# Reordering of the VectorE work inside the attention slots: the low half of the transposed probabilities runs one step later, and the key split becomes two calls

A Trainium2 kernel in raw Bass, reviewed for correctness before it was run.

## The reference

~~~python
import numpy as np
import jax
import jax.numpy as jnp
def _softmax(x, axis=-1):
    return jax.nn.softmax(x, axis=axis)
def _gelu(x):
    return jax.nn.gelu(x, approximate=True)
def _silu(x):
    return jax.nn.silu(x)
def _sigmoid(x):
    return jax.nn.sigmoid(x)
def _layernorm(x, axis=-1, eps=1e-05):
    m = jnp.mean(x, axis=axis, keepdims=True)
    v = jnp.var(x, axis=axis, keepdims=True)
    return (x - m) / jnp.sqrt(v + eps)
def _scatter_add(tgt, idx, src, axis=0):
    return tgt.at[idx].add(src)
def _segment_sum(src, seg, n):
    return jax.ops.segment_sum(src, seg, n)
kernel_name = 'mk_sandwich_d1_jaxref_r4_185ccd'
def setup_inputs(seed: int=0):
    np.random.seed(seed)
    _w = jnp.asarray
    def _L0_attn_setup():
        import jax, jax.numpy as jnp
        import numpy as np
        EMBED = 1024
        HEADS = 16
        HEAD_DIM = EMBED // HEADS
        ROT = 64
        B, S = (1, 512)
        MASK_VAL = -1000000000.0
        def _rotate_every_two(x):
            r = jnp.stack((x[..., 1::2], x[..., ::2]), axis=-1)
            return r.reshape(x.shape)
        def _fixed_pos_embedding(seq_len, rot_dim):
            inv_freq = 1.0 / 10000.0 ** (jnp.arange(0, rot_dim, 2, dtype=jnp.float32) / rot_dim)
            t = jnp.arange(seq_len, dtype=jnp.float32)
            sinusoid = jnp.einsum('i,j->ij', t, inv_freq)
            return (jnp.sin(sinusoid), jnp.cos(sinusoid))
        def _apply_rotary(x, sin, cos):
            sin = jnp.repeat(sin[None, :, None, :], 2, axis=3)
            cos = jnp.repeat(cos[None, :, None, :], 2, axis=3)
            return x * cos + _rotate_every_two(x) * sin
        key = jax.random.key(seed)
        ks = jax.random.split(key, 5)
        sc = 0.02
        return {'hidden_states': jax.random.normal(ks[0], (B, S, EMBED), jnp.float32), 'Wq': jax.random.normal(ks[1], (EMBED, EMBED), jnp.float32) * sc, 'Wk': jax.random.normal(ks[2], (EMBED, EMBED), jnp.float32) * sc, 'Wv': jax.random.normal(ks[3], (EMBED, EMBED), jnp.float32) * sc, 'Wo': jax.random.normal(ks[4], (EMBED, EMBED), jnp.float32) * sc}
    _L0_attn_in = _L0_attn_setup()
    def _L0_ffn_setup():
        import jax, jax.numpy as jnp
        import numpy as np
        ALPHA = 32
        R = 16
        SCALING = ALPHA / R
        key = jax.random.key(seed)
        k1, k2, k3, k4 = jax.random.split(key, 4)
        B_, S, D = (4, 512, 1024)
        H, r, O = (8, R, 1024)
        x = jax.random.normal(k1, (B_, S, D), dtype=jnp.float32)
        A = jax.random.normal(k2, (H, r, D), dtype=jnp.float32) * 0.02
        Bm = jax.random.normal(k3, (H, O, r), dtype=jnp.float32) * 0.02
        Wr = jax.random.normal(k4, (H, D), dtype=jnp.float32) * 0.02
        br = jnp.zeros((H,), dtype=jnp.float32)
        return {'x': x, 'A': A, 'B': Bm, 'Wr': Wr, 'br': br}
    _L0_ffn_in = _L0_ffn_setup()
    _d = {'L0_attn_hidden_states': _L0_attn_in['hidden_states'], 'L0_attn_Wq': _L0_attn_in['Wq'], 'L0_attn_Wk': _L0_attn_in['Wk'], 'L0_attn_Wv': _L0_attn_in['Wv'], 'L0_attn_Wo': _L0_attn_in['Wo'], 'L0_ffn_A': _L0_ffn_in['A'], 'L0_ffn_B': _L0_ffn_in['B'], 'L0_ffn_Wr': _L0_ffn_in['Wr'], 'L0_ffn_br': _L0_ffn_in['br']}
    _x0 = _d['L0_attn_hidden_states']
    _d['L0_attn_hidden_states'] = jax.random.normal(jax.random.fold_in(jax.random.key(seed), 1), (4, 512, 1024), dtype=_x0.dtype)
    del _x0
    return _d
def reference(L0_attn_hidden_states, L0_attn_Wq, L0_attn_Wk, L0_attn_Wv, L0_attn_Wo, L0_ffn_A, L0_ffn_B, L0_ffn_Wr, L0_ffn_br):
    def _L0_attn_ref(hidden_states, Wq, Wk, Wv, Wo):
        import jax, jax.numpy as jnp
        import numpy as np
        EMBED = 1024
        HEADS = 16
        HEAD_DIM = EMBED // HEADS
        ROT = 64
        B, S = (1, 512)
        MASK_VAL = -1000000000.0
        def _rotate_every_two(x):
            r = jnp.stack((x[..., 1::2], x[..., ::2]), axis=-1)
            return r.reshape(x.shape)
        def _fixed_pos_embedding(seq_len, rot_dim):
            inv_freq = 1.0 / 10000.0 ** (jnp.arange(0, rot_dim, 2, dtype=jnp.float32) / rot_dim)
            t = jnp.arange(seq_len, dtype=jnp.float32)
            sinusoid = jnp.einsum('i,j->ij', t, inv_freq)
            return (jnp.sin(sinusoid), jnp.cos(sinusoid))
        def _apply_rotary(x, sin, cos):
            sin = jnp.repeat(sin[None, :, None, :], 2, axis=3)
            cos = jnp.repeat(cos[None, :, None, :], 2, axis=3)
            return x * cos + _rotate_every_two(x) * sin
        b, s, e = hidden_states.shape
        q = (hidden_states @ Wq).reshape(b, s, HEADS, HEAD_DIM)
        k = (hidden_states @ Wk).reshape(b, s, HEADS, HEAD_DIM)
        v = (hidden_states @ Wv).reshape(b, s, HEADS, HEAD_DIM)
        sin, cos = _fixed_pos_embedding(s, ROT)
        q = jnp.concatenate([_apply_rotary(q[..., :ROT], sin, cos), q[..., ROT:]], axis=-1)
        k = jnp.concatenate([_apply_rotary(k[..., :ROT], sin, cos), k[..., ROT:]], axis=-1)
        q = q.transpose(0, 2, 1, 3)
        k = k.transpose(0, 2, 1, 3)
        v = v.transpose(0, 2, 1, 3)
        logits = jnp.einsum('bhqd,bhkd->bhqk', q, k)
        causal = jnp.tril(jnp.ones((s, s), dtype=bool))[None, None]
        logits = jnp.where(causal, logits, MASK_VAL)
        logits = logits / jnp.sqrt(jnp.float32(HEAD_DIM))
        attn = jax.nn.softmax(logits, axis=-1)
        out = jnp.einsum('bhqk,bhkd->bhqd', attn, v)
        out = out.transpose(0, 2, 1, 3).reshape(b, s, e)
        return out @ Wo
    def _L0_ffn_ref(x, A, B, Wr, br):
        import jax, jax.numpy as jnp
        import numpy as np
        ALPHA = 32
        R = 16
        SCALING = ALPHA / R
        H = A.shape[0]
        router_logits = jnp.einsum('bsd,hd->bsh', x, Wr) + br
        scores = H * jax.nn.softmax(router_logits, axis=-1)
        low = jnp.einsum('bsd,hrd->bshr', x, A)
        out = jnp.einsum('bshr,hor,bsh->bso', low, B, scores)
        return SCALING * out
    x = L0_attn_hidden_states
    x = x + _layernorm(_L0_attn_ref(_layernorm(x, axis=-1), L0_attn_Wq, L0_attn_Wk, L0_attn_Wv, L0_attn_Wo), axis=-1)
    x = x + _layernorm(_L0_ffn_ref(_layernorm(x, axis=-1), L0_ffn_A, L0_ffn_B, L0_ffn_Wr, L0_ffn_br), axis=-1)
    return x
_drawn_inputs = setup_inputs
def setup_inputs(seed=0):
    import zlib
    import numpy as np
    out = dict(_drawn_inputs(seed))
    spreads = {'L0_ffn_br': (0.0, 0.1)}
    factors = {}
    for name, (base, spread) in spreads.items():
        noise = np.random.default_rng([zlib.crc32(name.encode()), seed]).standard_normal(out[name].shape)
        drawn = base * np.exp(spread * noise) if base else spread * noise
        out[name] = jnp.asarray(drawn.astype(out[name].dtype))
    for name, factor in factors.items():
        out[name] = (out[name] * factor).astype(out[name].dtype)
    return out
~~~

## The kernel before

This version passed the check below.

Parts that the change does not touch are left out, as marked.

~~~python
from contextlib import ExitStack
import concourse.bass as bass
from concourse import mybir
F32 = mybir.dt.float32
F32R = mybir.dt.float32r
ALU = mybir.AluOpType
ACT = mybir.ActivationFunctionType
AX = mybir.AxisListType
P = 128
EMBED = 1024
SEQ = 512
BATCHES = 4
HEADS = 16
DH = EMBED // HEADS
TOKENS = BATCHES * SEQ
KC = EMBED // P
PAIRS = HEADS // 2
QT = SEQ // P
STEPS = 2 * QT
HALVES = 2
UNITS = PAIRS * BATCHES
UPH = UNITS // HALVES
GROUP_MM = 3 * KC
MM_STEP = 3 * GROUP_MM // STEPS
TILES = TOKENS // P
EXPERTS = 8
RANK = 16
HR = EXPERTS * RANK
LOGITS = EXPERTS
WLT = 384
LN_STEPS = 5
ARW = HR + LOGITS
SCORE_SCALE = float(EXPERTS) * (32.0 / RANK)
EPS = 1e-5
MASKED = -1e30
SOFT = 0.5 * DH ** -0.5
CHUNKS = 8
Y_FIRST = (((0, 0), (0, 1), (0, 2)), ((0, 3), (0, 4)), ((1, 0), (1, 1)), ((1, 2), (1, 3)), ((1, 4), (0, 5)),
           ((1, 5),), ((0, 6), (1, 6)), ((0, 7), (1, 7)))
Y_SECOND = ((0, 1), (2, 3, 4), (5, 6, 7))
WO_EARLY = UPH - 2
WO_SLOT = STEPS * (UNITS - 2)
WO_AT = {STEPS * WO_EARLY + 4: 0} | {WO_SLOT + s: c for s, c in ((4, 1), (9, 2), (10, 3), (12, 4), (13, 5), (16, 6), (17, 7))}
WO_POOL_AT = {STEPS * WO_EARLY + 6: 0} | {WO_SLOT + s: c for s, c in ((6, 1), (9, 2), (10, 3), (13, 4), (16, 5), (17, 6), (18, 7))}
EARLY = TILES // 2
AHEAD = EARLY // 2
PART = KC // 2
HOLD_AT = (4, 7)
X_BANKS = (4, 5, 6, 7, 2, 3)
def sandwich_kernel(nc, x, wqkv, wo, ar, bt, br, cos, sin, scratch, out):
    with ExitStack() as ctx:
        def sb(stack, name, shape, dt=F32):
            return stack.enter_context(nc.sbuf_tensor(name, shape, dt))
        def sem(name):
            return ctx.enter_context(nc.semaphore(name))
        bank = [ctx.enter_context(nc.psum_tensor(f"bank{i}", [P, 512], F32)) for i in range(8)]
# ... lines 57 to 75 left out
        xT_hold = [nc.dram_tensor(f"xT_hold_{n}", (P, KC, 2 * SEQ), F32, kind="Internal").ap() for n in ("hi", "lo")]
# ... lines 77 to 111 left out
        mask = sb(sB, "mask", [P, SEQ])
        v_hl = sb(sB, "v_hl", [P, 2, QT, 2, 2 * DH], F32R)
        raw = sb(sB, "raw", [P, SEQ])
        sign = sb(sB, "sign", [P, 1])
# ... lines 116 to 120 left out
        rinv = sb(sB, "rinv", [P, 4])
        o_low = sb(sB, "o_low", [DH, SEQ])
        o_sum = sb(sB, "o_sum", [DH, 2, SEQ])
        low_masked = sb(sB, "low_masked", [P, P])
        hold_hi = xin[:, 1, :].rearrange("p (c t) -> p c t", c=KC)
# ... lines 126 to 247 left out
        def late(count, first):
            return not isinstance(count, int) or count >= first
        def real(u):
            return not isinstance(u, int) or 0 <= u < UNITS
        def trailing(u, s, lag):
            at = s - lag
# ... lines 254 to 263 left out
        def x_chunks(u, s):
            return ([], [0, 1], [], [2, 3], [4, 5], [6, 7], [], [])[s] if isinstance(u, int) and u == 0 else []
        def prepares(u, ahead):
            return u == 1 if isinstance(u, int) and u < 2 else ahead and not (isinstance(u, int) and u == 2 * AHEAD + 1)
        def ahead_tile(u):
            return u + EARLY - 2
        def x_buffer(n):
            if not isinstance(n, int) or n >= EARLY:
                return xin[:, 0, :], x_in[0], 16 * (n - EARLY // 2 - 1)
            if n % 4 in (2, 3):
# ... lines 274 to 296 left out
        def half(k):
            return slice(512 * k, 512 * k + 512)
        def x2_bank(t, k):
            if isinstance(t, int) and t == 0 and k == 1:
# ... lines 301 to 308 left out
        def tiled(t):
            return not isinstance(t, int) or 0 <= t < TILES
        def ln_first(t):
            return TILES + 3 * t - 1 if late(t, 2) else TILES + 2 * t
# ... lines 313 to 317 left out
        def _(sp):
            def load_x(n):
                if not isinstance(n, int) or n >= EARLY:
                    sp.wait_ge(normed, n)
                elif n >= 4:
# ... lines 323 to 343 left out
            def store_o(u, pair, b, half, h):
                if real(u):
                    sp.wait_ge(osum_done, 2 * u + h + 1)
                    batch = 2 * half + b
# ... lines 348 to 380 left out
            def slot(pair, b, half, ahead=False):
                u = 2 * pair + b + UPH * half
                crossing = isinstance(pair, int) and pair == 0
                stored = (PAIRS - 1, half - 1) if crossing else (pair - 1, half)
                more = b == 0 and not (isinstance(u, int) and u >= UNITS - 2)
                n = pair + PAIRS * half + 1
                nxt = (pair + 1) % PAIRS if isinstance(pair, int) else pair + 1
                if isinstance(u, int) and u in (UPH - 1, UPH):
                    load_xT(u - UPH + 1)
                if prepares(u, ahead):
                    load_x(ahead_tile(u) + 1)
                if more:
                    load_w(0, n, nxt)
# ... lines 394 to 425 left out
                if ahead:
                    hold_x(ahead_tile(u), x_count(u, half, ahead))
            run_slots(sp, slot)
            sp.wait_ge(pv_done, HEADS * BATCHES)
            for h in range(2):
                sp.wait_ge(o_out[h], 16 * UNITS)
            def turn(t, i):
                more = tiled(t + 2) and not (isinstance(t, int) and t >= TILES - 2)
                if more and late(t, 2):
                    load_oT(t + 2, i)
# ... lines 436 to 458 left out
        def _(pool):
# ... lines 460 to 468 left out
            def divide(u, s):
                a, q, g = trailing(u, s, 1)
                if real(a):
                    pool.wait_ge(inv_done, g + 1)
                    pool.sem_inc(gate_pool, 1)
# ... lines 474 to 494 left out
            def slot(pair, b, half, ahead=False):
                u = 2 * pair + b + UPH * half
                n = pair + PAIRS * half
                for s in range(STEPS):
                    divide(u, s)
                    if s == 1 and b == 0 and real(u) and late(n, 1):
                        w_low(2, n)
                    if b == 1 and not (isinstance(u, int) and u >= UNITS - 1):
                        if s in (2, 5):
                            w_pairs(s // 5, n + 1)
# ... lines 505 to 540 left out
            def turn(t, i):
                if not final(t):
                    oT_low(t + 1, 1 - i)
                mixed(t - 2, i)
# ... lines 545 to 557 left out
        def _(act):
# ... lines 559 to 588 left out
            def exponent(u, s):
                a, q, g = trailing(u, s, 1)
                if real(a):
                    n = P * (q % QT + 1)
                    act.wait_ge(neg_done, g + 1)
# ... lines 594 to 596 left out
            def pt_high(u, s):
                a, q, g = trailing(u, s, 3)
                if real(a):
                    i, h = q % QT, q // QT
                    act.wait_ge(t_done, g + 1)
# ... lines 602 to 606 left out
            def q_high(u, b):
# ... lines 608 to 610 left out
                for h in range(2):
                    own = slice(DH * h, DH * h + DH)
                    act.activation(q_hl[own, b, h, :], rot[own, :], ACT.Copy).then_inc(qk_hi_done, 1)
            def k_high(u, b, h):
                own = slice(DH * h, DH * h + DH)
                act.wait_ge(rot_done, 2 * u + 2)
                act.activation(k_hh[own, b, h, :], rot[own, :], ACT.Copy).then_inc(qk_hi_done, 1)
            def v_raw(u, b):
                act.wait_ge(grp_done, 3 * u + 3)
                act.activation(raw[:, :], grp_ps[b][:, :], ACT.Copy).then_inc(v_read, 1)
            def v_high(u, b, fill):
                act.wait_ge(tr_done, fill + 1)
                if late(u, 2):
                    act.wait_ge(pv_done, 2 * (u - 1))
                act.activation(v_hl[:, b, :, :, 0:DH].rearrange("p j h d -> p (j h) d"),
                               tr_ps[:, :].rearrange("p (j d) -> p j d", d=DH), ACT.Copy).then_inc(v_hi_done, 1)
            def o_lower(a, h):
                n = 2 * a + h
                act.wait_ge(pv_done, n + 1)
                if late(n, 1):
                    act.wait_ge(osum_done, n)
                act.activation(o_low[:, :], o_ps[DH:2 * DH, :], ACT.Copy).then_inc(olow_done, 1)
            def first_slot():
                x_chunk(1, 0)
# ... lines 635 to 644 left out
            def slot(pair, b, half, ahead=False):
# ... lines 646 to 651 left out
                for s in range(STEPS):
                    exponent(u, s)
                    if s == 0 and real(u - 1):
                        v_raw(u - 1, 1 - b)
                    if s == 2 and real(u - 1):
                        v_high(u - 1, 1 - b, fill)
                    if prepares(u, ahead) and s == 6:
                        ln_start(ahead_tile(u) + 1)
                    pt_high(u, s)
                    if s == 1 and real(u - 2):
                        o_lower(u - 2, 0)
                    if s == 5 and real(u - 2) and not (isinstance(u, int) and u > UNITS):
                        o_lower(u - 2, 1)
                    if real(u):
                        if s == 0 and b == 0 and late(n, 1):
                            w_high(2, n)
                        if s == 3:
                            q_high(u, b)
                        if s == 6:
                            k_high(u, b, 0)
                            k_high(u, b, 1)
                        if b == 1 and not (isinstance(u, int) and u == UNITS - 1):
                            if s == 6:
                                w_high(1, n + 1)
                    if ahead and s in HOLD_AT:
                        hold_chunk(u, HOLD_AT.index(s), fill)
                    if b == 1 and s == 4 and not (isinstance(u, int) and u >= UNITS - 1):
                        w_high(0, n + 1)
                    if prepares(u, ahead) and s == 7:
                        if ahead:
                            act.wait_ge(tr_done, fill + 3)
                        x_normal(ahead_tile(u) + 1)
                    if isinstance(u, int) and u == UNITS - 1 and s in (3, 6):
                        act.wait_ge(grp_done, 3 * u + s // 3)
# ... lines 686 to 770 left out
            def turn(t, i):
                ln_start(ln_first(t - 1))
                if not final(t):
                    oT_high(t + 1, 1 - i, 8 * (t + i) + 16)
                logits_exp(t - 2)
# ... lines 776 to 787 left out
                    wlT_high(t - 1)
            x2T_high(0, 0)
            x2T_high(0, 1)
            for t in range(2, 6):
                turn(t, t % 2)
            with act.Fori(6, TILES - 2, 2) as t:
                turn(t, 0)
                turn(t + 1, 1)
            for t in range(TILES - 2, TILES):
                turn(t, t % 2)
            last, before = TILES - 1, TILES - 2
            ln_start(ln_first(last))
            x2T_high(last, 0)
            x2T_high(last, 1)
            ln_start(ln_second(last))
            for k, written in enumerate((x1_half, x1_done)):
                act.wait_ge(written, TILES)
                act.activation(x1_shifted[:, half(k)], x1_last[:, half(k)], ACT.Identity, bias=nm1[:, 1:2], scale=1.0
                               ).then_inc(last_z, 1)
            logits_exp(last)
            wlT_high(last)
            ln_start(ln_third(before))
            mixture(before, 0)
            ln_start(ln_third(last))
            mixture(last, 1)
            act.wait_ge(last_shift, 1)
            act.dma_start(out[last * P:TILES * P, half(1)], res[:, 1, half(1)]).then_inc(out_out[1], 16)
        @block.vector
        def _(dve):
            def ln_stats(src):
                dve.bn_stats(stats[:, 0, :], src[0]).then_inc(ln_stat, 1)
                dve.bn_stats(stats[:, 1, :], src[1]).then_inc(ln_stat, 1)
            def ln_variance(n):
                dve.wait_ge(ln_stat, 3 * n + 2)
                dve.sem_inc(gate_dve, 1)
                dve.bn_aggr(mv[:, :], stats[:, :, :].rearrange("p a b -> p (a b)")).then_inc(ln_stat, 1)
                dve.wait_ge(ln_stat, 3 * n + 3)
                dve.tensor_scalar(hv[:, :], mv[:, 1:2], EPS, -0.5, ALU.add, ALU.mult).then_inc(ln_dve, 1)
            def ln_scale(n, over=rstd, shift=nmr, read_by=None):
                dve.wait_ge(ln_act, 2 * n + 2)
                dve.wait_ge(ln_dve, LN_STEPS * n + 1)
                dve.tensor_scalar(rr[:, :], r0[:, :], hv[:, 0:1], r0[:, 0:1], ALU.mult, ALU.mult).then_inc(ln_dve, 1)
                dve.tensor_scalar(nm0[:, :], mv[:, 0:1], r0[:, 0:1], -1.0, ALU.mult, ALU.mult).then_inc(ln_dve, 1)
                if read_by is not None:
                    dve.wait_ge(normed, read_by)
                dve.wait_ge(ln_dve, LN_STEPS * n + 2)
                dve.tensor_scalar(over[:, :], rr[:, :], 1.5, r0[:, 0:1], ALU.add, ALU.mult).then_inc(ln_dve, 1)
                dve.wait_ge(ln_dve, LN_STEPS * n + 3)
                dve.tensor_scalar(shift[:, 0:1], rr[:, :], 1.5, nm0[:, 0:1], ALU.add, ALU.mult).then_inc(ln_dve, 1)
            def x_scale(n):
                ln_scale(n, rstd, nmr, n if late(n, 1) else None)
            def x_stats(n):
                tile, loaded, count = x_buffer(n)
                dve.wait_ge(loaded, count)
                ln_stats([tile[:, 0:512], tile[:, 512:1024]])
            def x_half(n, k):
                tile, loaded, count = x_buffer(n)
                dve.wait_ge(loaded, count)
                dve.bn_stats(stats[:, k, :], tile[:, 512 * k:512 * k + 512]).then_inc(ln_stat, 1)
            def x_variance(n):
                x_stats(n)
                ln_variance(n)
            def x_chunk(batch, c):
                dve.wait_ge(tr_hi, x_fill(batch, c) + 1)
                at = (slice(None), batch % 2, slice(4 * (c % 2), 4 * (c % 2) + 4),
                      slice(P * (c // 2), P * (c // 2) + P))
                dve.tensor_tensor(xT_lo[at], x_bank(batch, c)[:, :].rearrange("p (c t) -> p c t", c=4),
                                  xT_hi[at].bitcast(F32), ALU.subtract).then_inc(tr_lo, 1)
            def hold_chunk(u, c, half, ahead):
                dve.wait_ge(tr_hi, x_count(u, half, ahead) + c + 1)
                if c == 0:
                    dve.wait_ge(held, 32 * (u - 1))
                at = (slice(None), slice(PART * c, PART * c + PART), slice(None))
                dve.tensor_tensor(hold_lo[at].bitcast(F32R), tr_ps[:, :].rearrange("p (c t) -> p c t", c=PART),
                                  hold_hi[at], ALU.subtract).then_inc(tr_lo, 1)
            def negate(u, s):
                a, q, g = trailing(u, s, 1)
                if real(a):
                    n = P * (q % QT + 1)
                    dve.wait_ge(s_done, g + 1)
                    if late(g, 4):
                        dve.wait_ge(t_done, g - 3)
                    dve.sem_inc(gate_dve, 1)
                    added = mask[:, SEQ - n:SEQ]
                    if q % QT == 0:
                        added = low_masked[:, :]
                        dve.tensor_tensor(added, sc_ps[0][:, P:2 * P], mask[:, SEQ - P:SEQ], ALU.add).then_inc(low_added, 1)
                        dve.wait_ge(low_added, 2 * a + q // QT + 1)
                        dve.sem_inc(gate_dve, 1)
                    dve.tensor_tensor_reduce(prob[:, q % 4, 0:n], sc_ps[q % 2][:, 0:n], added,
                                             -SOFT, 3e38, ALU.add, ALU.min, nmax[:, q % 4:q % 4 + 1]
                                             ).then_inc(neg_done, 1)
            def invert(u, s):
                a, q, g = trailing(u, s, 1)
                if real(a):
                    dve.wait_ge(exp_done, g + 1)
                    if late(g, 4):
                        dve.wait_ge(prob_done, g - 3)
                    dve.reciprocal(rinv[:, q % 4:q % 4 + 1], rsum[:, q % 4:q % 4 + 1]).then_inc(inv_done, 1)
            def pt_low(u, s):
                a, q, g = trailing(u, s, 3)
                if real(a):
                    i, h = q % QT, q // QT
                    dve.wait_ge(pt_hi_done, g + 1)
                    at = (slice(None), h, slice(0, i + 1), slice(P * i, P * i + P))
                    dve.tensor_tensor(pT_lo[at], pt_ps[q % 2][:, 0:P * (i + 1)].rearrange("p (j t) -> p j t", j=i + 1),
                                      pT_hi[at].bitcast(F32), ALU.subtract).then_inc(pt_lo_done, 1)
            def rotate(u, b, k):
                m = 2 * u + k
                dve.wait_ge(grp_done, 3 * u + k + 1)
                if late(m, 1):
                    dve.wait_ge(qk_hi_done, 4 * u + 2 * k)
                    dve.wait_ge(qk_lo_done, 4 * u + 2 * k)
                dve.tensor_tensor(rot[:, :], grp_ps[(b + k) % 2][:, :], rope[:, :], ALU.mult).then_inc(rot_done, 1)
            def q_low(u, b, h):
                own, other = slice(DH * h, DH * h + DH), slice(DH * (1 - h), DH * (1 - h) + DH)
                dve.wait_ge(qk_hi_done, 4 * u + 1 + h)
                dve.tensor_tensor(q_hl[other, b, h, :], rot[own, :], q_hl[own, b, h, :].bitcast(F32),
                                  ALU.subtract).then_inc(qk_lo_done, 1)
            def k_low(u, b, h):
                own, other = slice(DH * h, DH * h + DH), slice(DH * (1 - h), DH * (1 - h) + DH)
                dve.wait_ge(qk_hi_done, 4 * u + 3 + h)
                dve.tensor_tensor(k_lo[own, b, h, :], rot[own, :], k_hh[own, b, h, :].bitcast(F32), ALU.subtract)
                dve.tensor_copy(k_hh[other, b, h, :], k_hh[own, b, h, :]).then_inc(qk_lo_done, 1)
            def v_low(u, b):
                dve.wait_ge(v_hi_done, u + 1)
                dve.tensor_tensor(v_hl[:, b, :, :, DH:2 * DH].rearrange("p j h d -> p (j h) d"),
                                  tr_ps[:, :].rearrange("p (j d) -> p j d", d=DH),
                                  v_hl[:, b, :, :, 0:DH].rearrange("p j h d -> p (j h) d").bitcast(F32),
                                  ALU.subtract).then_inc(v_lo_done, 1)
            def o_add(a, h):
                dve.wait_ge(olow_done, 2 * a + h + 1)
                if late(a, 1):
                    dve.wait_ge(o_out[h], 16 * a)
                dve.tensor_tensor(o_sum[:, h, :], o_ps[0:DH, :], o_low[:, :], ALU.add).then_inc(osum_done, 1)
            def first_slot():
                x_half(6, 1)
                ln_variance(6)
                rotate(0, 0, 0)
                x_scale(6)
                x_variance(7)
                x_chunk(1, 0)
                x_scale(7)
                x_chunk(1, 1)
                q_low(0, 0, 0)
                q_low(0, 0, 1)
                rotate(0, 0, 1)
                for c in range(2, CHUNKS):
                    x_chunk(1, c)
                k_low(0, 0, 0)
            def slot(pair, b, half, ahead=False):
                u = 2 * pair + b + UPH * half
                if isinstance(u, int) and u == 0:
                    first_slot()
                    return
                for s in range(STEPS):
                    negate(u, s)
                    if prepares(u, ahead) and s == 4:
                        x_variance(ahead_tile(u) + 1)
                    if real(u):
                        if s in (3, 6):
                            rotate(u, b, s // 6)
                    closing = isinstance(u, int) and u >= UNITS
                    leads = ahead or (isinstance(u, int) and u == UNITS - 1)
                    if leads and s == 7:
                        k_low(u, b, 0)
                    if closing and s == 0 and real(u - 1):
                        k_low(u - 1, 1 - b, 1)
                    invert(u, s)
                    if s == 2 and real(u - 1):
                        v_low(u - 1, 1 - b)
                    pt_low(u, s)
                    if s == 0 and not closing and real(u - 1):
                        k_low(u - 1, 1 - b, 1)
                    if s == 1 and real(u - 2):
                        o_add(u - 2, 0)
                    if s == 6 and real(u - 2) and not (closing and u > UNITS):
                        o_add(u - 2, 1)
                    if real(u):
                        if s in (4, 5):
                            q_low(u, b, s - 4)
                        if s == 7 and not leads:
                            k_low(u, b, 0)
                    if prepares(u, ahead) and s == 6:
                        x_scale(ahead_tile(u) + 1)
                    if ahead and s in HOLD_AT:
                        hold_chunk(u, HOLD_AT.index(s), half, ahead)
                    if isinstance(u, int) and u == UNITS + 1:
                        if s == 1:
                            y_variance(0, 0)
                        if s == 3:
                            dve.memset(br_sb[:, 0:HR], 0.0).then_inc(br_zeroed, 1)
                            dve.memset(ones[:, :], 1.0).then_inc(ones_set, 1)
                            y_scale(0, 0)
                            x1_half_sum(0, 0, 0)
                            x1_half_sum(0, 0, 1)
                            x1_stats(0, 0, 0)
                            x1_stats(0, 0, 1)
                            ln_variance(ln_second(0))
                            o_add(u - 2, 1)
                            x1_scale(0)
                            dve.wait_ge(ffn_hi_done, 1)
                            dve.tensor_tensor(ar_lo, ar_raw[:, :, :], ar_hi.bitcast(F32), ALU.subtract
                                              ).then_inc(ffn_lo_done, 1)
            def half_stats(k, src):
                dve.bn_stats(stats[:, k, :], src).then_inc(ln_stat, 1)
            def y_scale(t, i):
                ln_scale(ln_first(t), rs1, nm1[:, i:i + 1])
            def x1_half_sum(t, i, k):
                if k == 0:
                    dve.wait_ge(ln_dve, LN_STEPS * (ln_first(t) + 1))
                    dve.wait_ge(xres_in[i], 8 * (t - i) + 16)
                    if late(t, 2) and not final(t):
                        dve.wait_ge(res_done, t - 1)
                dve.scalar_tensor_tensor(out=x1_of(t, i)[:, half(k)], in0=y_ps[i][k][:, :], scalar=rs1[:, 0:1],
                                         in1=xres[:, i, half(k)], op0=ALU.mult, op1=ALU.add
                                         ).then_inc((x1_half, x1_done)[k], 1)
            def x1_stats(t, i, k):
                dve.wait_ge((x1_half, x1_done)[k], t + 1)
                half_stats(k, x1_of(t, i)[:, half(k)])
            def x1_scale(t):
                ln_scale(ln_second(t), rs2, nm2)
            def low_base(t):
                dve.wait_ge(ln_dve, LN_STEPS * (ln_second(t) + 1))
                dve.scalar_tensor_tensor(out=base[:, :], in0=col_sum[:, :], scalar=nm2[:, 0:1], in1=br_sb[:, :],
                                         op0=ALU.mult, op1=ALU.add).then_inc(base_done, 1)
            def y_variance(t, i):
                dve.wait_ge(y_done, t + 1)
                ln_stats([y[:, :] for y in y_ps[i]])
                ln_variance(ln_first(t))
            for h in range(2):
                dve.memset(k_lo[DH * (1 - h):DH * (1 - h) + DH, :, h, :].bitcast(F32), 0.0).then_inc(k_zeroed, 1)
            dve.wait_ge(consts, 4)
            dve.tensor_reduce(sign[:, :], ident[:, 1:P:2], AX.X, ALU.add).then_inc(rope_set, 1)
            dve.wait_ge(rope_set, 1)
            dve.tensor_scalar(sign[:, :], sign[:, :], -2.0, 1.0, ALU.mult, ALU.add).then_inc(rope_set, 1)
            def next_variance(n):
                dve.wait_ge(ln_dve, LN_STEPS * n)
                ln_variance(n)
            x_variance(0)
            x_stats(1)
            x_scale(0)
            next_variance(1)
            x_scale(1)
            x_stats(2)
            next_variance(2)
            x_stats(3)
            x_scale(2)
            next_variance(3)
            x_chunk(0, 0)
            x_chunk(0, 1)
            x_scale(3)
            x_chunk(0, 2)
            x_chunk(0, 3)
            x_half(4, 0)
            x_chunk(0, 4)
            x_half(4, 1)
            next_variance(4)
            for c in range(5, CHUNKS):
                x_chunk(0, c)
            x_scale(4)
            x_stats(5)
            next_variance(5)
            x_half(6, 0)
            x_scale(5)
            dve.wait_ge(tables_in, 32)
            dve.wait_ge(rope_set, 2)
            dve.scalar_tensor_tensor(out=rope[:, :], in0=raw[:, :], scalar=sign[:, 0:1], in1=rope[:, :],
                                     op0=ALU.mult, op1=ALU.add).then_inc(rope_set, 1)
            run_slots(dve, slot)
            def e_stats(t, k):
                dve.wait_ge((e0_done, e_done)[k], t + 1)
                half_stats(k, e_bank(t, k)[:, :])
            def e_scale(t, i):
                if final(t):
                    ln_scale(ln_third(t), rstd_last, nmr_last)
                    return
                ln_scale(ln_third(t), rstd, nm3, mixed_by(t - 1))
                dve.wait_ge(ln_dve, LN_STEPS * (ln_third(t) + 1))
                dve.tensor_tensor(nmr[:, :], nm3[:, :], nm1[:, i:i + 1], ALU.add).then_inc(shifted, 1)
            def low_sum(t):
                m = 5 * t
                dve.wait_ge(low_done, t + 1)
                dve.wait_ge(base_done, t + 1)
                dve.scalar_tensor_tensor(out=low_lo[:, :], in0=o_ps[:, ARW:2 * ARW], scalar=rs2[:, 0:1], in1=base[:, :],
                                         op0=ALU.mult, op1=ALU.add).then_inc(soft_dve, 1)
                dve.wait_ge(soft_dve, m + 1)
                dve.scalar_tensor_tensor(out=low[:, :], in0=o_ps[:, 0:ARW], scalar=rs2[:, 0:1], in1=low_lo[:, :],
                                         op0=ALU.mult, op1=ALU.add).then_inc(soft_dve, 1)
                dve.wait_ge(soft_dve, m + 2)
                dve.tensor_reduce(lmax[:, :], low[:, HR:ARW], AX.X, ALU.max, negate=True).then_inc(soft_dve, 1)
            def weigh(t):
                m = 5 * t
                dve.wait_ge(soft_exp, t + 1)
                dve.reciprocal(linv[:, :], lsum[:, :]).then_inc(soft_dve, 1)
                dve.wait_ge(soft_dve, m + 4)
                dve.tensor_scalar(score[:, :], lexp[:, :], linv[:, 0:1], SCORE_SCALE, ALU.mult, ALU.mult
                                  ).then_inc(soft_dve, 1)
                dve.wait_ge(soft_dve, m + 5)
                if late(t, 1):
                    dve.wait_ge(wlt_done, t)
                dve.tensor_tensor(wlow[:, :].rearrange("p (h r) -> p h r", h=EXPERTS),
                                  low[:, 0:HR].rearrange("p (h r) -> p h r", h=EXPERTS),
# ... lines 1091 to 1184 left out
        def _(pe):
# ... lines 1186 to 1203 left out
            def hold_chunk(u, c, half, ahead):
                pe.wait_ge(normed, ahead_tile(u) + 1)
                if c == 0:
                    pe.wait_ge(v_hi_done, u)
# ... lines 1208 to 1225 left out
            def project(u, b, n, half, first, count, early=False):
                for mm in range(first, first + count):
                    k, at = mm // GROUP_MM, mm % GROUP_MM
                    c, part = at // 3, at % 3
                    if at == 0:
                        pe.wait_ge(w_hi_done[k], n + 1)
                        pe.wait_ge(w_lo_done[k], n + 1)
                        if k == 1 and late(u, 1):
                            pe.wait_ge(v_read, u)
                        elif k == 2 or late(u, 1):
                            pe.wait_ge(rot_done, 2 * u + k // 2)
                        if isinstance(u, int) and u == 0 and k == 0 and early:
# ... lines 1238 to 1246 left out
                    halved = isinstance(u, int) and u == 0 and k == 0
                    cols = slice(0 if not halved or early else SEQ // 2, SEQ // 2 if early else SEQ)
                    done = pe.matmul(grp_ps[(b + k) % 2][:, cols], w, xt[:, cols], start=at == 0, stop=at == GROUP_MM - 1)
                    if at == GROUP_MM - 1 and not early:
                        done.then_inc(grp_done, 1)
            def scores(u, s, b):
                a, q, g = trailing(u, s, 1)
                if real(a):
                    ab = (b + 1 + (s - 1) // STEPS) % 2
                    i, h = q % QT, q // QT
# ... lines 1257 to 1259 left out
                    if late(g, 2):
                        pe.wait_ge(neg_done, g - 1)
                    qc, kc = slice(P * i, P * i + P), slice(0, P * i + P)
                    if i == 0:
                        pe.matmul(sc_ps[0][:, 0:2 * P].rearrange("p (a n) -> p a n", a=2), q_hl[:, ab, h, qc],
# ... lines 1265 to 1269 left out
            def turn_probs(u, s):
                a, q, g = trailing(u, s, 3)
                if real(a):
                    pe.wait_ge(prob_done, g + 1)
                    if late(g, 2):
# ... lines 1275 to 1280 left out
            def attend(a, b, h):
                if real(a):
                    g = STEPS * a + QT * h + QT - 1
                    pe.wait_ge(pt_hi_done, g + 1)
# ... lines 1285 to 1290 left out
                    for j in (0, 1, 3, 2):
                        cols = slice(P * j, SEQ)
                        if j != 2:
                            pe.matmul(o_ps[:, cols], v_hl[:, b, j, h, :], pT_hi[:, h, j, cols], start=j == 0, stop=False)
                        pe.matmul(o_ps[0:DH, cols], v_hl[:, b, j, h, 0:DH], pT_lo[:, h, j, cols], start=False, stop=False)
                        if j == 2:
                            last = pe.matmul(o_ps[:, cols], v_hl[:, b, j, h, :], pT_hi[:, h, j, cols], start=False, stop=True)
                    last.then_inc(pv_done, 1)
            def y_half(t, i, k, c0, c1):
# ... lines 1300 to 1312 left out
                for c in range(c0, c1):
                    if isinstance(t, int) and t == 0 and k == 0:
                        pe.wait_ge(wo_hi_done, c + 1)
                        pe.wait_ge(wo_lo_done, c + 1)
                    cols = slice(512 * k, 512 * k + 512)
                    last = products(y_ps[i][k][:, :], [(oT_hi[:, i, c, :], wo_hi[c][:, cols]),
                                                       (oT_lo[:, i, c, :], wo_hi[c][:, cols]),
# ... lines 1320 to 1324 left out
            def slot(pair, b, half, ahead=False):
                u = 2 * pair + b + UPH * half
                n = pair + PAIRS * half
                for s in range(STEPS):
                    third = MM_STEP // 3
                    def project_third(k):
                        if real(u):
                            project(u, b, n, half, MM_STEP * s + third * k, third)
                    project_third(0)
                    if s == 2 and real(u - 1):
                        v_turn(u - 1, x_count(u, half, ahead))
                    scores(u, s, b)
# ... lines 1337 to 1363 left out
            def x2_turn(t, i, k):
# ... lines 1365 to 1368 left out
                elif isinstance(t, int) and t == 0:
                    pe.wait_ge(pt_hi_done, STEPS * UNITS)
                    pe.wait_ge(pt_lo_done, STEPS * UNITS)
                elif not (final(t) and k == 1):
                    pe.wait_ge(x2T_hi_done, 2 * t + k)
                    pe.wait_ge(x2T_lo_done, 2 * t + k)
# ... lines 1375 to 1399 left out
            def experts_half(t, k):
                if k == 0:
# ... lines 1402 to 1407 left out
                    elif late(t, 1):
                        pe.wait_ge(normed, mixed_by(t - 1))
                cols = slice(512 * k, 512 * k + 512)
                last = products(e_bank(t, k)[:, :], [(wlT_hi[:, :], bt_hi[:, cols]), (wlT_lo[:, :], bt_hi[:, cols]),
                                                     (wlT_hi[:, :], bt_lo[:, cols])], True, True)
# ... lines 1413 to 1475 left out
def kernel(L0_attn_hidden_states, L0_attn_Wq, L0_attn_Wk, L0_attn_Wv, L0_attn_Wo, L0_ffn_A, L0_ffn_B, L0_ffn_Wr,
# ... lines 1477 to 1487 left out
    br = np.tile(np.asarray(L0_ffn_br)[None, :], (P, 1))
    inv = (np.float32(1.0) / np.float32(10000.0) ** (np.arange(0, DH, 2, dtype=np.float32) / np.float32(DH)))
    angle = np.tile(np.repeat(inv.astype(np.float32), 2), 2)[:, None] * np.arange(SEQ, dtype=np.float32)[None, :]
    arrays = {
# ... lines 1492 to 1501 left out
    args = {n: nc.dram_tensor(f"in_{n}", a.shape, F32, kind="ExternalInput").ap() for n, a in arrays.items()}
    scratch = nc.dram_tensor("attention_out", (HEADS, DH, TOKENS), F32, kind="Internal").ap()
    out = nc.dram_tensor("out", (TOKENS, EMBED), F32, kind="ExternalOutput").ap()
# ... lines 1505 to 1509 left out
~~~

## The change

The change reorders the VectorE instruction stream of each attention slot so that work whose inputs are already available fills the wait between `negate` and `invert`. `pt_low` moves one step later and sits right after `negate`, together with the q and k low parts. The copy of the high k half across partitions becomes `k_across`, which runs after `invert`. The closing slots first catch up the deferred `pt_low`, then run it in its own step so the tail is not delayed.

~~~diff
--- before.py
+++ after.py
@@ -904,11 +904,13 @@
                 dve.wait_ge(qk_hi_done, 4 * u + 1 + h)
                 dve.tensor_tensor(q_hl[other, b, h, :], rot[own, :], q_hl[own, b, h, :].bitcast(F32),
                                   ALU.subtract).then_inc(qk_lo_done, 1)
             def k_low(u, b, h):
-                own, other = slice(DH * h, DH * h + DH), slice(DH * (1 - h), DH * (1 - h) + DH)
+                own = slice(DH * h, DH * h + DH)
                 dve.wait_ge(qk_hi_done, 4 * u + 3 + h)
                 dve.tensor_tensor(k_lo[own, b, h, :], rot[own, :], k_hh[own, b, h, :].bitcast(F32), ALU.subtract)
+            def k_across(u, b, h):
+                own, other = slice(DH * h, DH * h + DH), slice(DH * (1 - h), DH * (1 - h) + DH)
                 dve.tensor_copy(k_hh[other, b, h, :], k_hh[own, b, h, :]).then_inc(qk_lo_done, 1)
             def v_low(u, b):
                 dve.wait_ge(v_hi_done, u + 1)
                 dve.tensor_tensor(v_hl[:, b, :, :, DH:2 * DH].rearrange("p j h d -> p (j h) d"),
@@ -934,41 +936,44 @@
                 rotate(0, 0, 1)
                 for c in range(2, CHUNKS):
                     x_chunk(1, c)
                 k_low(0, 0, 0)
+                k_across(0, 0, 0)
             def slot(pair, b, half, ahead=False):
                 u = 2 * pair + b + UPH * half
                 if isinstance(u, int) and u == 0:
                     first_slot()
                     return
+                closing = isinstance(u, int) and u >= UNITS
                 for s in range(STEPS):
                     negate(u, s)
-                    if prepares(u, ahead) and s == 4:
-                        x_variance(ahead_tile(u) + 1)
+                    if not closing or s == 0:
+                        pt_low(u, s - 1)
+                    if s == 0 and real(u - 1):
+                        k_low(u - 1, 1 - b, 1)
+                    if real(u):
+                        if s in (4, 5):
+                            q_low(u, b, s - 4)
+                        if s == 7:
+                            k_low(u, b, 0)
+                    invert(u, s)
+                    if closing:
+                        pt_low(u, s)
+                    if s == 0 and real(u - 1):
+                        k_across(u - 1, 1 - b, 1)
                     if real(u):
                         if s in (3, 6):
                             rotate(u, b, s // 6)
-                    closing = isinstance(u, int) and u >= UNITS
-                    leads = ahead or (isinstance(u, int) and u == UNITS - 1)
-                    if leads and s == 7:
-                        k_low(u, b, 0)
-                    if closing and s == 0 and real(u - 1):
-                        k_low(u - 1, 1 - b, 1)
-                    invert(u, s)
+                        if s == 7:
+                            k_across(u, b, 0)
                     if s == 2 and real(u - 1):
                         v_low(u - 1, 1 - b)
-                    pt_low(u, s)
-                    if s == 0 and not closing and real(u - 1):
-                        k_low(u - 1, 1 - b, 1)
                     if s == 1 and real(u - 2):
                         o_add(u - 2, 0)
                     if s == 6 and real(u - 2) and not (closing and u > UNITS):
                         o_add(u - 2, 1)
-                    if real(u):
-                        if s in (4, 5):
-                            q_low(u, b, s - 4)
-                        if s == 7 and not leads:
-                            k_low(u, b, 0)
+                    if prepares(u, ahead) and s == 4:
+                        x_variance(ahead_tile(u) + 1)
                     if prepares(u, ahead) and s == 6:
                         x_scale(ahead_tile(u) + 1)
                     if ahead and s in HOLD_AT:
                         hold_chunk(u, HOLD_AT.index(s), half, ahead)
~~~

## The check

The check is the build for the chip, then a run in the instruction-level simulator with its race detector on. The run must end, and the outputs must be finite and agree with the reference within bounds. The ways it can end:

A. it passes
B. a data race: two accesses to the same memory (SBUF, PSUM or DRAM) that nothing orders, a PSUM bank conflict among them
C. a semaphore race: a wait that different increments can meet, or an increment or clear that is not ordered with a wait and can change what the wait sees
D. deadlock or hang: instructions wait on each other for ever, whether the build finds the cycle, the simulator stops, or the run times out
E. NaN or inf turns up in an output or on the way
F. wrong values: finite, but they differ from the reference by more than the check allows
G. a read of memory that was never written or still holds another tile's data, or an access out of bounds
H. the build refuses the kernel: no space, an operand or instruction that the hardware rules do not allow, or a check of the builder such as low-precision accumulation
I. the chip stops the program with an error

## The review, before the run

**Index model.** `scores` uses `ab = (b + 1 + (s - 1) // STEPS) % 2`, so `trailing(u, s, lag)` gives `a = u - 1 + (s - lag) // 8` and `q = (s - lag) % 8`. `UNITS` is 32, and the closing slots are 32 and 33, since the code tests `u == UNITS + 1`.

**k split.** The subtract in `k_low` still carries no increment. `k_across` follows it on the same queue and makes the one `qk_lo_done` increment. Per unit the count stays at two q and two k increments. `rotate` waits for `4 * u + 2 * k`, and the matching `k_across` calls (s=7, then s=0 of the next slot) precede the `rotate` at s=3. Safe.

**q_low and rotate.** `q_low` at s=4 and 5 falls between the rotations at s=3 and 6, so `rot` is not overwritten early. `rotate` now follows `invert`, which needs `exponent` of that step. ACT issues that before `q_high` and `k_high`, so there is no cycle.

**x_variance.** It moves later within s=4. ACT's `ln_start` is at s=6 and `x_scale` is still at s=6. Safe.

**Delayed pt_low in ordinary slots.** `pt_low(u, -1)` is `a = u-2, q = 4`, exactly what slot u-1 no longer does at s=7. For u=1 it gives a=-1 and is skipped. Every g is covered once through slot 31. `pT_lo` for q=3 is now written at s=7 and for q=7 at s=3, both after `negate`. An `attend` at s=7 or s=3 after `scores` still works. An earlier `attend` would deadlock, but its place is not shown. `o_lower` at s=1 and s=5 suggests it is late enough.

**Closing slots: least trust.** The guards are `if not closing or s == 0: pt_low(u, s - 1)` and `if closing: pt_low(u, s)`.
- Slot 32, s=0: `pt_low(32, -1)` is a=30, q=4, the real catch-up. `pt_low(32, 0)` is q=5.
- Slot 32, s=7: `pt_low(32, 7)` is a=31, q=4, g=252. `pt_lo_done` becomes 253.
- Slot 33, s=0: `pt_low(33, -1)` is again a=31, q=4. `real(31)` holds, so it runs a second time and `pt_lo_done` becomes 254.
- Then q=5 gives 255, q=6 gives 256 and q=7 gives 257.

The catch-up is needed only on entering slot 32, but `s == 0` also admits it in slot 33.

**First consequence.** The repeated instruction reads `pt_ps[0]`. PE's `turn_probs` for q=6 (g=254) writes the same bank. Its reuse wait is presumably for g-1 = 253, which the first q=4 pass already satisfies. It also needs `prob_done` 255, which follows from `invert(32, 7)`. That comes before the repeat, so nothing orders the repeated VectorE read against the PE write. If the transpose lands first, the repeat also stores a wrong low part for q=4. The Trainium skill's PSUM page says two engines on one bank and quadrant at once is a collision.

**Second consequence.** `attend(31, ·, 1)` has g=255 and would wait for 256 on `pt_lo_done`. With the extra increment, 256 is reached after q=6. PE may then read `pT_lo[:, 1, j, cols]` up to column 512 while VectorE still writes q=7's columns 384 to 511. `pt_hi_done` at 256 releases both sides and does not order them. `x2_turn` for t=0 also waits with `pe.wait_ge(pt_lo_done, STEPS * UNITS)`, that is 256, and with the extra increment this wait no longer covers q=7's read.

**Other classes.** An extra increment on a `wait_ge` semaphore only releases early, so it cannot hang. All `pt_lo_done` increments come from VectorE in order, so this is a miscount and not competing increments. Operands and shapes are unchanged, and the repeated instruction reads written memory.

Chances: A 4, B 83, C 4, D 5, E 0, F 3, G 1, H 0, I 0.

Forecast: B

## The result

The version failed with a data race.

~~~text
RaceCondition: Single-core race (core 0)
WRITE(pT_lo) without proper synchronization with prior op WRITE(pT_lo) which is DVE instruction #1597, but this WRITE is only synchronized with DVE instructions through #1595.
Prior Instruction I-5633 : DVE TensorTensor wait:S[pt_hi_done]>=253 out=[dt.float32r@pT_lo_set+2048:[[4096, 128], [1, 128]]] in=[dt.float32@bank4_set:[[512, 128], [1, 128]], dt.float32@pT_hi_set+2048:[[4096, 128], [1, 128]]] op=AluOpType.subtract  update:S[pt_lo_done]++1
Current Instruction I-5639 : DVE TensorTensor wait:S[pt_hi_done]>=253 out=[dt.float32r@pT_lo_set+2048:[[4096, 128], [1, 128]]] in=[dt.float32@bank4_set:[[512, 128], [1, 128]], dt.float32@pT_hi_set+2048:[[4096, 128], [1, 128]]] op=AluOpType.subtract  update:S[pt_lo_done]++1
~~~

## The repair

A later version passed the same check. Against the failing version:

~~~diff
--- before.py
+++ after.py
@@ -940,19 +940,19 @@
                 k_across(0, 0, 0)
             def slot(pair, b, half, ahead=False):
                 u = 2 * pair + b + UPH * half
                 if isinstance(u, int) and u == 0:
                     first_slot()
                     return
                 closing = isinstance(u, int) and u >= UNITS
                 for s in range(STEPS):
                     negate(u, s)
-                    if not closing or s == 0:
+                    if not closing or (u == UNITS and s == 0):
                         pt_low(u, s - 1)
                     if s == 0 and real(u - 1):
                         k_low(u - 1, 1 - b, 1)
                     if real(u):
                         if s in (4, 5):
                             q_low(u, b, s - 4)
                         if s == 7:
                             k_low(u, b, 0)
                     invert(u, s)
~~~

## Why

The fault is the guard on the deferred `pt_low`: `if not closing or s == 0:` followed by `pt_low(u, s - 1)`.

The new order needs one catch-up. Ordinary slots run `pt_low` one step late, so slot 31 ends without its own step 7, and slot 32 has to do that step first. After that, closing slots use `if closing:` and `pt_low(u, s)`, which leaves nothing over. But `closing` is true for slots 32 and 33, so `s == 0` admits the catch-up in both.

Counting with lag 3 and taking a = u - 1 + (s - 3) // 8 and q = (s - 3) % 8, which the `ab` line of `scores` suggests (the body of `trailing` is left out) and the tool's wait values bear out:

- Slot 32, step 0: `pt_low(32, -1)` is a = 30, q = 4. This is the wanted catch-up.
- Slot 32, step 7: `pt_low(32, 7)` is a = 31, q = 4, so g = 8 * 31 + 4 = 252. It waits for `pt_hi_done` 253.
- Slot 33, step 0: `pt_low(33, -1)` is again a = 31, q = 4, g = 252, with the same wait. `real(31)` holds, so it is emitted.

The tool's two instructions match this. Both wait for `S[pt_hi_done]>=253`. Both write `pT_lo_set+2048` over 128 columns: h = 1 starts at QT * SEQ = 2048 elements, and i = 0 gives one block of 128. Both read `bank4_set`, and both increment `pt_lo_done`. I-5633 is the one from slot 32, and I-5639 is the repeat.

Both are VectorE instructions, and by the tool's account no wait between them covers the first write, so program order alone puts the repeat second. The repeat's own wait was already met for the first pass, so it proves nothing about the first pass having finished. The detector knows that VectorE instructions through #1595 are complete at that point, and the first write is #1597. It therefore reports an unordered write after write. Which earlier wait supplies #1595 is not settled by the text shown.

The repair changes one line, to `if not closing or (u == UNITS and s == 0):`. Slot 32 keeps its catch-up. Slot 33 goes straight to `pt_low(33, 0)`, which is q = 5, then q = 6 and q = 7, and later steps give a = 32 and do nothing. Every g from 0 to 255 now runs once, and `pt_lo_done` ends at 256, the value `STEPS * UNITS` that `x2_turn` waits for. In the failing version it would have ended at 257. This removes the surplus instruction and its increment, so it cures the fault and does not hide it.

The rest of the change stays in the version that passed: the `k_low` and `k_across` split, the moved `rotate`, `q_low`, `invert` and `x_variance`, and the one-step delay itself. None of it caused the failure.

The surplus increment could also have freed PE one step early. Whether those further races would have been reported is not known: the tool message shows one race, and the reuse waits in `turn_probs` and `attend` are in lines left out.

## On a chip

The two reported writes carry the same values as long as bank 4 still holds that transpose, and nothing shown measures harm from such a pair of writes on one queue. The larger risk follows from the code: the first pass has already counted as a finished read, so PE may refill the bank under the repeat, and the Trainium skill's PSUM page says that such an overlap raises an error and gives wrong data. Whether PE gets there in time depends on lines left out and was not run.

## The review in hindsight

The review found the fault and the letter. The deciding step was to evaluate the two closing slots separately with numbers: slot 32 at step 7 gives "a=31, q=4, g=252", and slot 33 at step 0 "is again a=31, q=4". Its remark that `s == 0` also admits the catch-up in slot 33 names exactly the condition that the repair tightens.

It did not name the pair the tool reported. It looked for trouble between the repeat and PE, and left out the repeat's write of `pT_lo` against the first pass's write. The same `pT_lo[at]` is the output of both calls, and no wait on `pt_lo_done` stands between them, so that pair could be read from the same arithmetic.

The remark about `x2_turn` holds for the count of that one wait, but `x2_turn` then writes `pt_ps[0]`, which q=7 does not read, and the review did not ask whether another wait still covers the same read. `x1_half_sum(0, 0, 0)` runs at s == 3 of slot 33, after the last `pt_low` in VectorE order, so the data path may still hold PE back. The line that would tell is left out.

## What to carry to other kernels

When a step is delayed by one trip and a catch-up call is added at a boundary, list every trip that the boundary condition admits and evaluate the indices in each. Here a flag true for two closing slots ran a one-time catch-up twice. Check that every work item occurs exactly once and that the semaphore ends at the total its last waiter names. A repeated write on one engine can be enough for the race detector, because a wait already met by the first pass does not order the second behind it.
